# A change to a kernel

A Trainium2 kernel in raw Bass. Each change is traced through the code before it is run; then its result is given, and at the end why.

## The inputs

From the reference program:

~~~python
kernel_name = 'mk_flamingo_gated_d1_seqx_r4_f5b802'
~~~

The reference program's inputs, by name, type and shape:

~~~text
x: float32 [4, 512, 512]
ctx_512: float32 [4, 512, 128]
g_xattn: float32 [1]
g_ffn: float32 [1]
L0_xattn_Wq: float32 [128, 128]
L0_xattn_Wk: float32 [128, 128]
L0_xattn_gamma_raw: float32 []
L0_ffn_gate_w: float32 [8, 512]
L0_ffn_w1: float32 [8, 1024, 512]
L0_ffn_w2: float32 [8, 512, 1024]
L0_ffn_w3: float32 [8, 1024, 512]
~~~

## The kernel

This version passes the check below. Parts that the changes do not touch are left out, as marked.

~~~python
from contextlib import ExitStack
import concourse.bass as bass
from concourse import mybir
F32 = mybir.dt.float32
F32R = mybir.dt.float32r
BF16 = mybir.dt.bfloat16
I8 = mybir.dt.int8
I32 = mybir.dt.int32
U32 = mybir.dt.uint32
ALU = mybir.AluOpType
ACT = mybir.ActivationFunctionType
AX = mybir.AxisListType
P = 128
B, N, D = 4, 512, 512
TOKENS = B * N
TB = N // P
TILES = B * TB
HALF = TILES // 2
KTH = int(N * 0.3)
SIM_SCALE = 1.0 / (32.0 ** 0.5 * 4.0)
EPS = 1e-5
XBUFS = 3
SOON = 2
EARLY = 2
E, I = 8, 1024
DC = D // P
IC = I // P
COLS = 512
REGION = TOKENS + P
META = D
# ... lines 31 to 37 stand in the diff
BIG = 3.0e38
MOST_BLOCKS = 2 * TOKENS // P + E
def build(nc, x, ctxT, wq_rows, wk_rows, gateT, weights, gains, out):
    routed = nc.dram_tensor("routed", (E * REGION, ROW), F32).ap()
    x_tiles = x.rearrange("(b i p) d -> b p i d", p=P, i=TB)
    out_tiles = out[0:TOKENS, :].rearrange("(b i p) d -> b p i d", p=P, i=TB)
    w_groups = weights.rearrange("e p (q n) -> e q p n", q=GROUPS)
    stack = ExitStack()
    with stack:
        def sb(name, shape, dt=F32, on=stack):
            return on.enter_context(nc.sbuf_tensor(name, shape, dt))
        def sem(name):
            return stack.enter_context(nc.semaphore(name))
        raw = sb("raw", [P, GROUPS, OPS * OPW])
        w_hi = [sb(f"w{q}_hi", [P, OPS, OPW], F32R) for q in range(2)]
        w_lo = [sb(f"w{q}_lo", [P, OPS, OPW], F32R) for q in range(2)]
        ident = sb("ident", [P, P])
# ... lines 55 to 59 left out
        y_row = sb("y_row", [P, 1], I32)
        no_shift = sb("no_shift", [P, 1], I32)
        early_blocks = sb("early_blocks", [P, 1], I32)
# ... lines 63 to 75 stand in the diff
        gain_in = sb("gain_in", [P, 3], F32, part1)
# ... lines 77 to 83 stand in the diff
        rsqrt_pow = sb("rsqrt_pow", [P, TB], F32, part1)
        low = sb("low", [P, TILES, 2], F32, part1)
        high = sb("high", [P, TILES, 2], F32, part1)
        probe = [sb(f"probe{k}", [P, TILES, 2], F32, part1) for k in range(2)]
# ... lines 88 to 97 left out
        rank8 = sb("rank8", [P, TILES, 8], F32, part1)
        pick = sb("pick", [P, TILES, 8], F32, part1)
        thr = sb("thr", [P, TILES], F32, part1)
        settled = sb("settled", [P, 1], F32, part1)
# ... lines 102 to 108 stand in the diff
        ln_s = sb("ln_s", [P, B, TB], F32, part1)
        ln_o = sb("ln_o", [P, 2, B, TB], F32, part1)
        score = sb("score", [P, TB, E], F32, part1)
        best = sb("best", [P, TB, 8], F32, part1)
        best_at = sb("best_at", [P, TB, 8], U32, part1)
        best_f = sb("best_f", [P, TB, 2], F32, part1)
        lead = sb("lead", [P, TB, 2], F32, part1)
# ... lines 116 to 119 left out
        mask = sb("mask", [P, TB, E], BF16, part1)
        before = sb("before", [P, B + 1, E], BF16, part1)
# ... lines 122 to 140 left out
        act_g = sb("act_g", [P, 2, COLS])
        h = sb("h", [P, 2, COLS])
        y = sb("y", [P, D])
# ... lines 144 to 150 stand in the diff
        IN_WORK = (4096 + TB * ROW + 2 * D) // N
        masked = [work[:, N * k:N * (k + 1)] for k in range(IN_WORK)]
        masked += [rows_own[:, :, :].rearrange("p i n -> p (i n)")[:, N * k:N * (k + 1)] for k in range(TILES - IN_WORK)]
        below = [raw[:, 2, TB * D + 128 * k:TB * D + 128 * (k + 1)].bitcast(I8) for k in range(TILES)]
# ... lines 155 to 169 stand in the diff
        ctx_in = [sem(f"ctx_in{b}") for b in range(B)]
        x_in = [sem(f"x_in{k}") for k in range(XBUFS)]
        raw_in = [sem(f"raw_in{q}") for q in range(GROUPS)]
        raw_in_0 = [sem(f"raw_in_0_{q}") for q in range(GROUPS)]
        hi_in = [sem(f"hi_in{q}") for q in range(2)]
        consts = sem("consts")
        wqk_mm, wqk_set = sem("wqk_mm"), sem("wqk_set")
        qk_mm, qk_out, sim_mm, sim_out = sem("qk_mm"), sem("qk_out"), sem("sim_mm"), sem("sim_out")
        sim_moments, sd_set = sem("sim_moments"), sem("sd_set")
# ... lines 179 to 192 stand in the diff
        table_set, pool_step = sem("table_set"), sem("pool_step")
        hi_set = [sem(f"hi_set{q}") for q in range(GROUPS)]
        lo_set = [sem(f"lo_set{q}") for q in range(GROUPS)]
        xtile_free, y_out = sem("xtile_free"), sem("y_out")
        xtile_in, xT_mm, xhi_set, xT_set = sem("xtile_in"), sem("xT_mm"), sem("xhi_set"), sem("xT_set")
        gate_mm, piece_done = [sem("gate_mm0"), sem("gate_mm1")], [sem(f"piece_done{q}") for q in range(GROUPS)]
        silu_set, h_set = [sem("silu_set0"), sem("silu_set1")], [sem("h_set0"), sem("h_set1")]
        hT_mm, hhi_set = [sem("hT_mm0"), sem("hT_mm1")], [sem("hhi_set0"), sem("hhi_set1")]
        hT_set = [sem("hT_set0"), sem("hT_set1")]
        y_set, y_added = sem("y_set"), sem("y_added")
# ... lines 203 to 210 left out
        def _(sp):
            sp.dma_start(wq[:, :], wq_rows).then_inc(wqk_in, 16)
            sp.dma_start(wk[:, :], wk_rows).then_inc(wqk_in, 16)
            for b in range(B):
                sp.dma_start(ctx_sb[:, b, :], ctxT[:, b, :]).then_inc(ctx_in[b], 16)
# ... lines 216 to 223 stand in the diff
                sp.dma_start(out_tiles[b], xb[k][:, :, :]).then_inc(x1_stored[k], 16)
                if b + XBUFS < B:
                    sp.wait_ge(x1_stored[k], 16)
                    sp.wait_ge(rows_set, TB * (b + 1))
                    sp.dma_start(xb[k][:, :, :], x_tiles[b + XBUFS]).then_inc(x_in[k], 16)
# ... lines 229 to 232 left out
            def fill_up(e, done):
                at = entry(sp, 4, e, 0, E * REGION - P)
                sp.dma_start(routed[bass.ds(at, P), :], pad[:, :]).then_inc(done, 16)
# ... lines 236 to 266 left out
        def _(pool):
            nc.gpsimd.memset(half_pow[:, :], 0.5)
            nc.gpsimd.memset(rsqrt_pow[:, :], -0.5)
            nc.gpsimd.memset(ident[:, :], 0.0)
            nc.gpsimd.memset(no_shift[:, :], 0)
            nc.gpsimd.memset(upper[:, :], 1.0)
            nc.gpsimd.memset(ones_b[:, :], 1.0)
# ... lines 274 to 279 stand in the diff
            nc.gpsimd.iota(token_no[:, :], [[P, TILES]], 0, 1)
            pool.drain()
            nc.gpsimd.affine_select(out=ident[:, :], in_=ident[:, :], compare_op=ALU.not_equal, fill=1.0,
# ... lines 283 to 287 left out
            nc.gpsimd.memset(small[:, 0:1], 0.0).then_inc(consts, 1)
            pool.wait_ge(consts, 1)
            pool.dma_start(out[TOKENS:TOKENS + P, :], pad[:, 0:D]).then_inc(y_added, 16)
            for half in range(2):
# ... lines 292 to 315 stand in the diff
                    for k in range(2):
                        nc.gpsimd.indirect_dma_start(
                            routed, bass.IndirectOffsetOnAxis(ap=place_i[:, b, i, k:k + 1], axis=0),
                            rows[b][:, i, :], None, bounds_check=E * REGION - 1, oob_is_err=True,
# ... lines 320 to 345 stand in the diff
            pool.wait_ge(table_set, 1)
            pool.wait_ge(y_added, 16)
            for k in range(XBUFS):
                pool.wait_ge(x1_stored[k], 16 * len(range(k, B, XBUFS)))
# ... lines 350 to 358 left out
            with pool.Fori(0, E - 1) as e:
                for q in range(GROUPS):
                    pool.wait_ge(lo_set[q], OPS * e + OPS)
# ... lines 362 to 367 left out
        def _(pe):
            pe.wait_ge(wqk_in, 32)
            nc.tensor.matmul(bank[7][:, 0:P], wq[:, :], wk[:, :], start=True, stop=True).then_inc(wqk_mm, 1)
            def project(b):
                pe.wait_ge(ctx_in[b], 16)
                nc.tensor.matmul(bank[4 + b % 2][:, :], wqk[:, :], ctx_sb[:, b, :], start=True, stop=True).then_inc(qk_mm, 1)
# ... lines 374 to 376 left out
            for b in range(B):
                pe.wait_ge(qk_out, b + 1)
                for i in range(TB):
                    if b > 0:
                        pe.wait_ge(sim_out, TB * (b - 1) + i + 1)
# ... lines 382 to 440 stand in the diff
            def three(out_ap, hi, lo, hi_w, lo_w, start, stop):
                nc.tensor.matmul(out_ap, hi, hi_w, start=start, stop=False)
                nc.tensor.matmul(out_ap, lo, hi_w, start=False, stop=False)
                return nc.tensor.matmul(out_ap, hi, lo_w, start=False, stop=stop)
            def transpose_x(n):
                pe.wait_ge(xtile_in, n * 16)
                for c in range(DC):
                    last = nc.tensor.transpose(bank[X_BANK][:, c * P:(c + 1) * P], xtile[:, c * P:(c + 1) * P], ident[:, :])
                last.then_inc(xT_mm, 1)
            def first_layer(s, which, c):
                into = (GATE if which == 0 else UP)[s]
                cols = slice(which * COLS, (which + 1) * COLS)
                last = three(bank[into][:, :], xT_hi[:, c, :], xT_lo[:, c, :], w_hi[s][:, c, cols], w_lo[s][:, c, cols],
                             c == 0, c == DC - 1)
                if c == DC - 1 and which == 0:
                    last.then_inc(gate_mm[s], 1)
                return last
            def transpose_h(s):
                for c in range(DC):
                    last = nc.tensor.transpose(bank[H_BANK[s]][:, c * P:(c + 1) * P], h[:, s, c * P:(c + 1) * P], ident[:, :])
                last.then_inc(hT_mm[s], 1)
            def second_layer(chunks):
                for k in chunks:
                    s, cols = k // DC, slice(k % DC * P, (k % DC + 1) * P)
                    w_cols = slice(k % 2 * COLS, (k % 2 + 1) * COLS)
                    last = three(bank[Y_BANK][:, :], hT_hi[:, s, cols], hT_lo[:, s, cols], w_hi[2][:, k // 2, w_cols],
# ... lines 467 to 506 left out
        def _(act):
# ... lines 508 to 515 left out
            def projected(b):
# ... lines 517 to 519 left out
                nc.scalar.activation(QT[b % 2], bank[4 + b % 2][:, :], ACT.Copy).then_inc(qk_out, 1)
            def similar(b):
                for i in range(TB):
                    act.wait_ge(sim_mm, b * TB + i + 1)
                    nc.scalar.activation(S[:, b * TB + i, :], bank[i][:, :], ACT.Copy).then_inc(sim_out, 1)
            def count(half, k):
                act.wait_ge(probe_set[half], k + 1)
                for n in range(ON_VECTOR, HALF):
                    t = half * HALF + n
                    last = nc.scalar.activation(signs[half * (HALF - ON_VECTOR) + n - ON_VECTOR], S[:, t, :], ACT.Sign,
                                                bias=probe[k % 2][:, t, 0:1], scale=-1.0, accum_out=act_sum[:, t:t + 1])
                last.then_inc(act_counted[half], 1)
            projected(0)
            projected(1)
            similar(0)
            projected(2)
# ... lines 536 to 543 stand in the diff
                    count(0, k + 1)
            def count_masked(t):
                return nc.scalar.activation(below[t], masked[t], ACT.Sign, bias=small[:, 6:7], scale=1.0,
                                            accum_out=act_sum[:, t:t + 1])
# ... lines 548 to 604 stand in the diff
                act.wait_ge(xT_mm, n)
                nc.scalar.activation(xT_hi[:, :, :], bank[X_BANK][:, :].rearrange("p (c n) -> p c n", c=DC), ACT.Copy).then_inc(xhi_set, 1)
            def silu(s, nth):
                act.wait_ge(gate_mm[s], nth)
                nc.scalar.activation(act_g[:, s, :], bank[GATE[s]][:, :], ACT.Silu).then_inc(silu_set[s], 1)
            def h_high(s, nth):
                act.wait_ge(hT_mm[s], nth)
                nc.scalar.activation(hT_hi[:, s, :], bank[H_BANK[s]][:, :], ACT.Copy).then_inc(hhi_set[s], 1)
# ... lines 613 to 615 left out
            act.wait_ge(raw_in_0[2], 16)
# ... lines 617 to 621 left out
            with act.Fori(0, E) as e:
                change = entry(act, 2, e, 0, 1 << 20)
                arrived = act.snap(e * 16 + 16)
                with blocks(act, e) as g:
                    nth = act.snap(g + 1)
                    with act.If(g == change):
                        done = [act.snap(g * OPS + j + 1) for j in range(OPS)]
# ... lines 629 to 654 left out
        def _(dve):
            V = nc.vector
# ... lines 657 to 674 stand in the diff
                    V.bn_stats(sim_stats[:, b, i, :], S[:, TB * b + i, :])
            def sim_spread(half):
                dve.drain()
                for t in range(half * HALF, (half + 1) * HALF):
                    last = V.bn_aggr(sim_mv[:, t, :], sim_stats[:, t // TB, t % TB, :])
                last.then_inc(sim_moments, 1)
            V.memset(low[:, :, 1], 296.6)
            V.memset(high[:, :, 1], 58.9)
            def first_probes(half):
                ts = slice(half * HALF, (half + 1) * HALF)
                dve.wait_ge(sd_set, half + 1)
                V.scalar_tensor_tensor(probe[0][:, ts, 0], sim_sd[:, ts], 0.5, sim_mv[:, ts, 0], ALU.mult, ALU.add).then_inc(probe_set[half], 1)
# ... lines 687 to 692 stand in the diff
                    V.tensor_scalar(flags[n], S[:, t, :], probe[k % 2][:, t, 0:1], None, ALU.is_ge, ALU.add,
                                    accum_out=probe[k % 2][:, t, 1:2])
            def all_counts(half, k):
                dve.wait_ge(act_counted[half], k + 1)
# ... lines 697 to 709 left out
            def second_probes(half):
                ts = slice(half * HALF, (half + 1) * HALF)
                all_counts(half, 0)
                V.scalar_tensor_tensor(frac[:, :], probe[0][:, ts, 1], -AIM, slope[:, ts], ALU.add, ALU.mult)
                dve.drain()
                V.tensor_tensor(probe[1][:, ts, 0], probe[0][:, ts, 0], frac[:, :], ALU.add).then_inc(probe_set[half], 1)
                tighten(half, 0)
            def next_probes(half, k):
                ts = slice(half * HALF, (half + 1) * HALF)
                all_counts(half, k)
                tighten(half, k)
                V.tensor_tensor(span[:, :, :], low[:, ts, :], high[:, ts, :], ALU.subtract)
                dve.drain()
                V.reciprocal(inv[:, :], span[:, :, 1])
                dve.drain()
                V.scalar_tensor_tensor(frac[:, :], low[:, ts, 1], -AIM, inv[:, :], ALU.add, ALU.mult)
                dve.drain()
                V.scalar_tensor_tensor(frac[:, :], frac[:, :], 0.95, span[:, :, 0], ALU.min, ALU.mult)
# ... lines 728 to 752 stand in the diff
            V.tensor_tensor(c1, tanh_x, small[:, 1:2], ALU.subtract)
# ... lines 754 to 769 stand in the diff
            V.copy_predicated(last_probe[:, :, 0], in_window[:, :], high[:, :, 0])
            dve.drain()
            V.memset(small[:, 6:7], BIG / 4).then_inc(probe_final, 1)
            dve.drain()
            for pair in range(TILES // 4):
                tiles = range(pair * 4, pair * 4 + 4)
# ... lines 776 to 778 left out
                for t in tiles:
                    V.tensor_tensor(masked[t], masked[t], S[:, t, :], ALU.add).then_inc(masked_set, 1)
                dve.drain()
                for t in tiles:
                    V.max(top8[:, t, :], masked[t]).then_inc(top8_set, 1)
            dve.wait_ge(all_counted, 1)
# ... lines 785 to 813 left out
            V.memset(small[:, 3:4], 0.0).then_inc(thr_set, 1)
            dve.drain()
            def mask_A(b):
                dve.wait_ge(sig_set, b + 1)
                for i in range(TB):
                    t = b * TB + i
                    last = V.scalar_tensor_tensor(A[b % 2][:, i, :], S[:, t, :], thr[:, t:t + 1], A[b % 2][:, i, :],
                                                  ALU.is_ge, ALU.mult)
# ... lines 822 to 844 stand in the diff
                V.tensor_tensor(chosen[:, :, :, :], expert_no[:, :, :, :], best_f[:, :, :].unsqueeze(3).to_broadcast([P, TB, 2, E]), ALU.is_equal)
                dve.drain()
                V.tensor_tensor(mask[:, :, :], chosen[:, :, 0, :], chosen[:, :, 1, :], ALU.add)
                V.tensor_reduce(mask_sum[:, :], chosen[:, :, :, :].rearrange("p i k e -> p e (i k)"), AX.X, ALU.add)
                dve.drain()
                V.tensor_tensor(before[:, b + 1, :], before[:, b, :], mask_sum[:, :], ALU.add).then_inc(mask_set, 1)
# ... lines 851 to 886 left out
                    V.tensor_copy(table[0:1, :], table_f[0:1, :]).then_inc(table_set, 1)
                if b == SOON - 1:
# ... lines 889 to 911 stand in the diff
                V.tensor_copy(meta_next[:, :], xtile[:, META:META + E])
                V.tensor_copy(token_next[:, :], xtile[:, ROW - 1:ROW].bitcast(I32)).then_inc(xtile_free, 1)
                V.tensor_tensor(xT_lo[:, :, :], bank[X_BANK][:, :].rearrange("p (c n) -> p c n", c=DC), xT_hi[:, :, :].bitcast(F32),
                                ALU.subtract).then_inc(xT_set, 1)
# ... lines 916 to 920 left out
            def product(s, nth, ups):
                dve.wait_ge(silu_set[s], nth)
                dve.wait_ge(piece_done[s], ups)
                V.tensor_tensor(h[:, s, :], bank[UP[s]][:, :], act_g[:, s, :], ALU.mult).then_inc(h_set[s], 1)
# ... lines 925 to 989 left out
~~~

## The check

Each version is built for the chip and then run in the instruction-level simulator with its race detector on. The run must end, and the outputs must be finite and agree with the reference within bounds. A version can fail by a data race, a semaphore race, a deadlock, NaN or inf, wrong values, a read of memory that it has not written, or a refusal by the build. The simulator fills memory that was never written with NaN and refuses most reads of bytes that still belong to an earlier tile. The race detector takes semaphore waits and drains, with what follows from them, as order. Queue order serves between TensorE's matmuls and transposes, except in the row-tile case below; on another engine it does not order a compute instruction's write after an earlier compute instruction's read, whatever the distance. It also counts as data races, when nothing orders them, two engines on one PSUM bank and 32-partition quadrant, reads included; two matmuls from different row tiles of one tiling mode into one bank and quadrant; and two Pool instructions in which different Q7 cores both read or both write the same 16 partitions, the cores being counted from each operand's start partition. A wait on an engine's compute instruction covers its earlier compute instructions. Most reads of SBUF or PSUM bytes last written under another tensor's name are refused, padding included.

## Change 1, to the kernel above

~~~diff
--- before.py
+++ after.py
@@ -31,7 +31,7 @@
 ROW = D + E + 1
 GROUPS, OPS, OPW = 3, 4, 1024
 SEARCH = 4
-ON_VECTOR = 2
+ON_VECTOR = 3
 WINDOW = 8
 AIM = KTH - (WINDOW + 1) / 2
 NEWTON = 180.5
@@ -63,13 +63,19 @@
         table = sb("table", [1, 5 * E], I32)
         pad = sb("pad", [P, ROW])
         part1 = ExitStack()
-        S = sb("S", [P, TILES, N], F32, part1)
-        work = sb("work", [P, 4096 + TB * ROW + 2 * D], F32, part1)
+        front = sb("front", [P, TILES * N + 4096 + TB * ROW + 2 * D], F32, part1)
+        S = front[:, 0:TILES * N].rearrange("p (t n) -> p t n", n=N)
+        work = front[:, TILES * N:TILES * N + 4096 + TB * ROW + 2 * D]
         xb_own = sb("xb_own", [P, XBUFS - 1, TB, D], F32, part1)
         rows_own = sb("rows_own", [P, TB, ROW], F32, part1)
         wq = sb("wq", [P, P], F32, part1)
         wk = sb("wk", [P, P], F32, part1)
         gate_w = sb("gate_w", [P, DC, E], F32, part1)
+        gate_c = sb("gate_c", [P, DC, E], F32, part1)
+        row_sum = sb("row_sum", [P, TILES], F32, part1)
+        minus_mean = sb("minus_mean", [P, B, TB], F32, part1)
+        spread = sb("spread", [P, TILES], F32, part1)
+        gap = sb("gap", [P, TB], F32, part1)
         upper = sb("upper", [P, P], BF16, part1)
         ones_b = sb("ones_b", [P, P], BF16, part1)
         ones_f = sb("ones_f", [P, 1], F32, part1)
@@ -77,7 +83,6 @@
         gain = sb("gain", [P, 6], F32, part1)
         tanh_x, gamma, tanh_f, c1, c2, neg_c1 = (gain[:, k:k + 1] for k in range(6))
         small = sb("small", [P, 16], F32, part1)
-        sim_stats = sb("sim_stats", [P, B, TB, 6], F32, part1)
         sim_mv = sb("sim_mv", [P, TILES, 2], F32, part1)
         sim_sd = sb("sim_sd", [P, TILES], F32, part1)
         half_pow = sb("half_pow", [P, TILES], F32, part1)
@@ -102,7 +107,7 @@
         settled_i = sb("settled_i", [P, 1], I32, part1)
         max8 = sb("max8", [P, 8], F32, part1)
         ln_stats = sb("ln_stats", [P, TB, 6], F32, part1)
-        ln_mv = sb("ln_mv", [P, 2, B, TB, 2], F32, part1)
+        ln_mv = sb("ln_mv", [P, B, TB, 2], F32, part1)
         ln_v = sb("ln_v", [P, 2, B, TB], F32, part1)
         ln_r = sb("ln_r", [P, 2, B, TB], F32, part1)
         ln_m = sb("ln_m", [P, 2, B, TB], F32, part1)
@@ -144,7 +149,11 @@
         w_hi.append(sb("w2_hi", [P, OPS, OPW], F32R))
         w_lo.append(sb("w2_lo", [P, OPS, OPW], F32R))
         ctx_sb = work[:, 0:2048].rearrange("p (b n) -> p b n", b=B)
-        wqk = work[:, 4096 + TB * ROW:4096 + TB * ROW + P]
+        EARLY_AT = 4096 + TB * ROW
+        base_score = wk[:, :].rearrange("p (b i e) -> p b i e", b=B, e=E)
+        wqk = work[:, EARLY_AT:EARLY_AT + P]
+        ones = work[:, EARLY_AT + P:EARLY_AT + 2 * P]
+        sim_stats = work[:, EARLY_AT + 2 * P:EARLY_AT + 2 * P + 6 * TILES].rearrange("p (b i s) -> p b i s", b=B, s=6)
         QT = [work[:, 2048 + N * k:2048 + N * (k + 1)] for k in range(2)]
         flags = [work[:, 3072 + 256 * k:3328 + 256 * k].bitcast(BF16) for k in range(ON_VECTOR)]
         signs = [work[:, 3840 + 128 * k:3968 + 128 * k].bitcast(I8) for k in range(2 * (HALF - ON_VECTOR))]
@@ -155,15 +164,18 @@
         left_over = masked[TILES - 1]
         A = [work[:, 2048 * k:2048 * (k + 1)].rearrange("p (i n) -> p i n", i=TB) for k in range(2)]
         rows = [rows_own, work[:, 4096:4096 + TB * ROW].rearrange("p (i n) -> p i n", i=TB),
-                S[:, :, :].rearrange("p t n -> p (t n)")[:, TILES * N - TB * ROW:].rearrange("p (i n) -> p i n", i=TB), rows_own]
-        xfT = [work[:, 4096 + TB * ROW + D * k:4096 + TB * ROW + D * (k + 1)] for k in range(2)]
+                front[:, 3 * TB * N:3 * TB * N + TB * ROW].rearrange("p (i n) -> p i n", i=TB), rows_own]
+        even = [S[:, TB * k:TB * (k + 1), :] for k in (0, 1, 2, 1)]
+        xfT = [[raw[:, 1, D * k:D * (k + 1)] for k in range(2)]] * XBUFS + [[work[:, EARLY_AT + D * k:EARLY_AT + D * (k + 1)] for k in range(2)]]
         xb = [xb_own[:, k, :, :] for k in range(XBUFS - 1)] + [raw[:, 2, 0:TB * D].rearrange("p (i n) -> p i n", i=TB)]
         bank = [stack.enter_context(nc.psum_tensor(f"bank{k}", [P, COLS], F32)) for k in range(8)]
         GATE, UP, Y_BANK, X_BANK = (0, 2), (1, 3), 7, 6
         H_BANK = (4, 5)
-        scores_ps = bank[6][:, 0:TB * E].rearrange("p (i e) -> p i e", e=E)
-        rank_ps = bank[7][:, 0:TB * E].rearrange("p (i e) -> p i e", e=E)
-        early_ps = bank[7][:, TB * E:TB * E + 1]
+        scores_ps = bank[6][:, 128:128 + TILES * E].rearrange("p (b i e) -> p b i e", b=B, e=E)
+        base_ps = bank[7][:, 128:128 + TILES * E].rearrange("p (b i e) -> p b i e", b=B, e=E)
+        gate_ps = bank[6][:, 64:64 + E]
+        rank_ps = bank[5][:, 0:TB * E].rearrange("p (i e) -> p i e", e=E)
+        early_ps = bank[5][:, TB * E:TB * E + 1]
         total_ps = bank[0][:, 0:E]
         settled_ps = bank[6][0:1, 64:65]
         wqk_in, gate_in, gain_in_s = sem("wqk_in"), sem("gate_in"), sem("gain_in_s")
@@ -179,14 +191,16 @@
         probe_set = [sem("probe_set0"), sem("probe_set1")]
         act_counted = [sem("act_counted0"), sem("act_counted1")]
         probe_final, masked_set = sem("probe_final"), sem("masked_set")
-        top8_set, all_counted = sem("top8_set"), sem("all_counted")
+        top8_set, half_counted, all_counted = sem("top8_set"), sem("half_counted"), sem("all_counted")
         settled_set, settled_mm, thr_set = sem("settled_set"), sem("settled_mm"), sem("thr_set")
         gains_act, gains_set = sem("gains_act"), sem("gains_set")
-        ln1_stats, ln2_stats, base_set = sem("ln1_stats"), sem("ln2_stats"), sem("base_set")
+        ln1_stats, base_set = sem("ln1_stats"), sem("base_set")
         ln1_set, ln2_set, pads_in = sem("ln1_set"), sem("ln2_set"), sem("pads_in")
         sig_set, A_set, AA_mm, x1_set = sem("sig_set"), sem("A_set"), sem("AA_mm"), sem("x1_set")
         x1_stored = [sem(f"x1_stored{k}") for k in range(XBUFS)]
         rows_set, xfT_mm, xfT_out, scores_mm = sem("rows_set"), sem("xfT_mm"), sem("xfT_out"), sem("scores_mm")
+        gate_sums, gate_set, base_mm, base_out, even_out = sem("gate_sums"), sem("gate_set"), sem("base_mm"), sem("base_out"), sem("even_out")
+        ones_set, mean_set, spread_set = sem("ones_set"), sem("mean_set"), sem("spread_set")
         lead_set, share_set, mask_set, rank_mm = sem("lead_set"), sem("share_set"), sem("mask_set"), sem("rank_mm")
         place_set, routed_in, total_mm = sem("place_set"), [sem(f"routed_in{b}") for b in range(B)], sem("total_mm")
         early_set, first_pads_in = sem("early_set"), sem("first_pads_in")
@@ -216,8 +230,9 @@
             for b in range(XBUFS):
                 sp.dma_start(xb[b][:, :, :], x_tiles[b]).then_inc(x_in[b], 16)
             sp.dma_start(gate_w[:, :, :], gateT).then_inc(gate_in, 16)
-            for q in range(2):
-                sp.dma_start(raw[:, q, :], w_groups[0, q]).then_inc(raw_in_0[q], 16)
+            sp.dma_start(raw[:, 0, :], w_groups[0, 0]).then_inc(raw_in_0[0], 16)
+            sp.wait_ge(base_mm, TB * XBUFS)
+            sp.dma_start(raw[:, 1, :], w_groups[0, 1]).then_inc(raw_in_0[1], 16)
             for b in range(B):
                 k = b % XBUFS
                 sp.wait_ge(x1_set, TB * (b + 1))
@@ -274,6 +289,7 @@
             nc.gpsimd.memset(ones_f[:, :], 1.0)
             nc.gpsimd.memset(pad[:, :], 0.0)
             nc.gpsimd.memset(before[:, 0, :], 0.0)
+            nc.gpsimd.memset(ones, 1.0).then_inc(ones_set, 1)
             nc.gpsimd.iota(rank8[:, :, :], [[0, TILES], [1, 8]], 1, 0, allow_small_or_imprecise_dtypes=True)
             nc.gpsimd.iota(expert_no[:, :, :, :], [[0, 2 * TB], [1, E]], 0, 0, allow_small_or_imprecise_dtypes=True)
             nc.gpsimd.iota(region_row[:, :, :], [[0, TB], [REGION, E]], 0, 0, allow_small_or_imprecise_dtypes=True)
@@ -292,24 +308,25 @@
                 ts = slice(half * HALF, (half + 1) * HALF)
                 pool.wait_ge(sim_moments, half + 1)
                 nc.gpsimd.tensor_tensor(sim_sd[:, ts], sim_mv[:, ts, 1], half_pow[:, ts], ALU.pow).then_inc(sd_set, 1)
-                if half == 0:
-                    pool.wait_ge(x_in[1], 16)
-                    for q in range(2):
-                        pool.dma_start(w_hi[q][:, :, :].rearrange("p j n -> p (j n)"), w_groups[0, q]).then_inc(hi_in[q], 16)
+            for q in range(2):
+                pool.dma_start(w_hi[q][:, :, :].rearrange("p j n -> p (j n)"), w_groups[0, q]).then_inc(hi_in[q], 16)
             steps = [0]
             def then(instruction):
                 steps[0] += 1
                 instruction.then_inc(pool_step, 1)
                 pool.wait_ge(pool_step, steps[0])
-            def scales(k, b, stats, done):
-                pool.wait_ge(stats, b + 1)
-                then(nc.gpsimd.tensor_scalar(ln_v[:, k, b, :], ln_mv[:, k, b, :, 1], EPS, 1.0, ALU.add, ALU.mult))
-                then(nc.gpsimd.tensor_tensor(ln_r[:, k, b, :], ln_v[:, k, b, :], rsqrt_pow[:, :], ALU.pow))
-                then(nc.gpsimd.tensor_tensor(ln_m[:, k, b, :], ln_r[:, k, b, :], ln_mv[:, k, b, :, 0], ALU.mult))
-                if k == 0:
-                    nc.gpsimd.tensor_scalar(ln_s[:, b, :], ln_r[:, k, b, :], c1, 1.0, ALU.mult, ALU.add)
-                nc.gpsimd.tensor_scalar(ln_o[:, k, b, :], ln_m[:, k, b, :], neg_c1 if k == 0 else -1.0, 1.0,
-                                        ALU.mult, ALU.mult).then_inc(done, 1)
+            def base_scales(b):
+                pool.wait_ge(ln1_stats, b + 1)
+                then(nc.gpsimd.tensor_scalar(ln_v[:, 0, b, :], ln_mv[:, b, :, 1], EPS, 1.0, ALU.add, ALU.mult))
+                then(nc.gpsimd.tensor_tensor(ln_r[:, 0, b, :], ln_v[:, 0, b, :], rsqrt_pow[:, :], ALU.pow))
+                then(nc.gpsimd.tensor_tensor(ln_m[:, 0, b, :], ln_r[:, 0, b, :], ln_mv[:, b, :, 0], ALU.mult))
+                nc.gpsimd.tensor_scalar(ln_s[:, b, :], ln_r[:, 0, b, :], c1, 1.0, ALU.mult, ALU.add)
+                nc.gpsimd.tensor_scalar(ln_o[:, 0, b, :], ln_m[:, 0, b, :], neg_c1, 1.0, ALU.mult, ALU.mult).then_inc(ln1_set, 1)
+            def row_scales(b):
+                pool.wait_ge(spread_set, b + 1)
+                then(nc.gpsimd.tensor_scalar(ln_v[:, 1, b, :], spread[:, TB * b:TB * (b + 1)], 1.0 / D, EPS, ALU.mult, ALU.add))
+                then(nc.gpsimd.tensor_tensor(ln_r[:, 1, b, :], ln_v[:, 1, b, :], rsqrt_pow[:, :], ALU.pow))
+                nc.gpsimd.tensor_tensor(ln_o[:, 1, b, :], ln_r[:, 1, b, :], minus_mean[:, b, :], ALU.mult).then_inc(ln2_set, 1)
             def route(b, tiles):
                 pool.wait_ge(place_set, b + 1)
                 for i in tiles:
@@ -320,26 +337,19 @@
                         ).then_inc(routed_in[b], 16)
             pool.wait_ge(gains_set, 1)
             for b in range(EARLY):
-                scales(0, b, ln1_stats, ln1_set)
+                base_scales(b)
                 pool.drain()
                 for i in range(TB):
                     nc.gpsimd.tensor_scalar(xb[b][:, i, :], xb[b][:, i, :], ln_s[:, b, i:i + 1],
                                             ln_o[:, 0, b, i:i + 1], ALU.mult, ALU.add).then_inc(base_set, 1)
-            for q in range(2):
-                pool.wait_ge(hi_in[q], 16)
-                pool.wait_ge(raw_in_0[q], 16)
-                for j in range(OPS):
-                    nc.gpsimd.tensor_tensor(w_lo[q][:, j, :], raw[:, q, j * OPW:(j + 1) * OPW], w_hi[q][:, j, :].bitcast(F32),
-                                            ALU.subtract).then_inc(lo_set[q], 1)
-            scales(0, 2, ln1_stats, ln1_set)
-            scales(1, 0, ln2_stats, ln2_set)
-            scales(1, 1, ln2_stats, ln2_set)
+            base_scales(2)
+            row_scales(0)
+            row_scales(1)
             route(0, range(TB))
-            scales(0, 3, ln1_stats, ln1_set)
-            scales(1, 2, ln2_stats, ln2_set)
-            route(1, range(TB // 2))
-            scales(1, 3, ln2_stats, ln2_set)
-            route(1, range(TB // 2, TB))
+            base_scales(3)
+            row_scales(2)
+            route(1, range(TB))
+            row_scales(3)
             route(2, range(TB))
             route(3, range(TB))
             pool.wait_ge(xT_set, 2)
@@ -382,59 +392,74 @@
                     nc.tensor.matmul(bank[i][:, :], QT[b % 2][:, i * P:(i + 1) * P], ctx_sb[:, b, :], start=True, stop=True).then_inc(sim_mm, 1)
                 if b + 2 < B:
                     project(b + 2)
+            pe.wait_ge(gate_in, 16)
+            pe.wait_ge(ones_set, 1)
+            for c in range(DC):
+                last = nc.tensor.matmul(gate_ps, ones, gate_w[:, c, :], start=(c == 0), stop=(c == DC - 1))
+            last.then_inc(gate_sums, 1)
+            def base_scores(b):
+                def transpose_tile(i):
+                    pe.wait_ge(base_set, TB * b + i + 1)
+                    if TB * b + i >= 1:
+                        pe.wait_ge(xfT_out, TB * b + i)
+                    for c in range(DC):
+                        last = nc.tensor.transpose(bank[4][:, c * P:(c + 1) * P], xb[b % XBUFS][:, i, c * P:(c + 1) * P], ident[:, :])
+                    last.then_inc(xfT_mm, 1)
+                transpose_tile(0)
+                for i in range(TB):
+                    if i + 1 < TB:
+                        transpose_tile(i + 1)
+                    pe.wait_ge(xfT_out, TB * b + i + 1)
+                    for c in range(DC):
+                        last = nc.tensor.matmul(base_ps[:, b, i, :], xfT[b][i % 2][:, c * P:(c + 1) * P], gate_c[:, c, :],
+                                                start=(c == 0), stop=(c == DC - 1))
+                    last.then_inc(base_mm, 1)
+            pe.wait_ge(consts, 1)
+            pe.wait_ge(gate_set, 1)
+            for b in range(XBUFS):
+                base_scores(b)
             pe.wait_ge(settled_set, 1)
-            pe.wait_ge(consts, 1)
             nc.tensor.matmul(settled_ps, ones_f[:, :], settled[:, :], start=True, stop=True).then_inc(settled_mm, 1)
-            def add_transposed(b, tiles):
+            def add_transposed(b):
                 At = A[b % 2]
                 pe.wait_ge(A_set, b + 1)
-                for i in tiles:
+                for i in range(TB):
                     if b > 0:
-                        pe.wait_ge(x1_set, TB * (b - 1) + i + 1)
+                        pe.wait_ge(even_out, TB * (b - 1) + i + 1)
                     nc.tensor.matmul(bank[i][:, :], ident[:, :], At[:, i, :], start=True, stop=False)
                     for j in range(TB):
                         last = nc.tensor.matmul(bank[i][:, j * P:(j + 1) * P], At[:, j, i * P:(i + 1) * P],
                                                 ident[:, :], start=False, stop=(j == TB - 1))
                     last.then_inc(AA_mm, 1)
-            def scores(b):
-                if b == 0:
-                    pe.wait_ge(gate_in, 16)
-                def transpose_tile(i):
-                    pe.wait_ge(rows_set, TB * b + i + 1)
-                    if TB * b + i >= 2:
-                        pe.wait_ge(xfT_out, TB * b + i - 1)
+            def even_scores(b):
+                pe.wait_ge(even_out, TB * (b + 1))
+                for i in range(TB):
                     for c in range(DC):
-                        last = nc.tensor.transpose(bank[4 + i % 2][:, c * P:(c + 1) * P], rows[b][:, i, c * P:(c + 1) * P], ident[:, :])
-                    last.then_inc(xfT_mm, 1)
-                transpose_tile(0)
-                for i in range(TB):
-                    if i + 1 < TB:
-                        transpose_tile(i + 1)
-                    pe.wait_ge(xfT_out, TB * b + i + 1)
-                    for c in range(DC):
-                        last = nc.tensor.matmul(scores_ps[:, i, :], xfT[i % 2][:, c * P:(c + 1) * P], gate_w[:, c, :],
+                        last = nc.tensor.matmul(scores_ps[:, b, i, :], even[b][:, c, i * P:(i + 1) * P], gate_c[:, c, :],
                                                 start=(c == 0), stop=(c == DC - 1))
-                    last.then_inc(scores_mm, 1)
+                last.then_inc(scores_mm, 1)
             def ranks(b):
                 pe.wait_ge(mask_set, b + 1)
-                for i in range(TB):
-                    nc.tensor.matmul(rank_ps[:, i, :], upper[:, :], mask[:, i, :], start=True, stop=False)
-                    for j in range(i):
-                        nc.tensor.matmul(rank_ps[:, i, :], ones_b[:, :], mask[:, j, :], start=False, stop=False)
-                    last = nc.tensor.matmul(rank_ps[:, i, :], ones_b[:, :], before[:, b, :], start=False, stop=True)
+                nc.tensor.matmul(rank_ps, upper[:, :], mask[:, :, :], start=True, stop=False)
+                for j in range(TB - 1):
+                    nc.tensor.matmul(rank_ps[:, j + 1:, :], ones_b[:, :], mask[:, j:j + 1, :].to_broadcast([P, TB - 1 - j, E]),
+                                     start=False, stop=False)
+                last = nc.tensor.matmul(rank_ps, ones_b[:, :], before[:, b:b + 1, :].to_broadcast([P, TB, E]), start=False, stop=True)
                 if b == SOON - 1:
                     last = nc.tensor.matmul(early_ps, ones_b[:, :], before[:, b + 1, 0:1], start=True, stop=True)
                 last.then_inc(rank_mm, 1)
-            add_transposed(0, range(TB))
-            add_transposed(1, range(TB))
-            scores(0)
-            for b in range(1, B):
-                if b + 1 < B:
-                    add_transposed(b + 1, range(TB // 2))
-                ranks(b - 1)
-                if b + 1 < B:
-                    add_transposed(b + 1, range(TB // 2, TB))
-                scores(b)
+            add_transposed(0)
+            add_transposed(1)
+            even_scores(0)
+            add_transposed(2)
+            even_scores(1)
+            ranks(0)
+            add_transposed(3)
+            ranks(1)
+            even_scores(2)
+            base_scores(3)
+            even_scores(3)
+            ranks(2)
             pe.wait_ge(mask_set, B)
             nc.tensor.matmul(total_ps, ones_b[:, :], before[:, B, :], start=True, stop=True).then_inc(total_mm, 1)
             ranks(B - 1)
@@ -536,8 +561,8 @@
             similar(1)
             projected(3)
             similar(2)
+            similar(3)
             count(0, 0)
-            similar(3)
             for k in range(SEARCH):
                 count(1, k)
                 if k + 1 < SEARCH:
@@ -548,57 +573,85 @@
             def split_high(q, steps):
                 for j in steps:
                     nc.scalar.activation(w_hi[q][:, j, :], raw[:, q, j * OPW:(j + 1) * OPW], ACT.Copy).then_inc(hi_set[q], 1)
-            act.wait_ge(probe_final, 1)
-            for t in range(TILES):
-                act.wait_ge(masked_set, t + 1)
-                last = count_masked(t)
-            last.then_inc(all_counted, 1)
+            def xfT_copies(b):
+                for i in range(TB):
+                    act.wait_ge(xfT_mm, TB * b + i + 1)
+                    if TB * b + i >= 2:
+                        act.wait_ge(base_mm, TB * b + i - 1)
+                    nc.scalar.activation(xfT[b][i % 2], bank[4][:, :], ACT.Copy).then_inc(xfT_out, 1)
+                act.wait_ge(base_mm, TB * (b + 1))
+                nc.scalar.activation(base_score[:, b, :, :], base_ps[:, b, :, :], ACT.Copy).then_inc(base_out, 1)
+            def late_base(b):
+                act.wait_ge(ln1_set, b + 1)
+                for i in range(TB):
+                    nc.scalar.activation(xb[b % XBUFS][:, i, :], xb[b % XBUFS][:, i, :], ACT.Identity,
+                                         bias=ln_o[:, 0, b, i:i + 1], scale=ln_s[:, b, i:i + 1]).then_inc(base_set, 1)
             def sigmoids(b):
                 if b >= 2:
                     act.wait_ge(AA_mm, TB * (b - 1))
                 act.wait_ge(top8_set, TILES // 2)
-                act.wait_ge(all_counted, 1)
                 nc.scalar.activation(A[b % 2], S[:, b * TB:(b + 1) * TB, :], ACT.Sigmoid, scale=SIM_SCALE).then_inc(sig_set, 1)
-            def xfT_copies(b):
-                for i in range(TB):
-                    act.wait_ge(xfT_mm, TB * b + i + 1)
-                    if TB * b + i >= 2:
-                        act.wait_ge(scores_mm, TB * b + i - 1)
-                    nc.scalar.activation(xfT[i % 2], bank[4 + i % 2][:, :], ACT.Copy).then_inc(xfT_out, 1)
-            def normal_rows(b):
-                act.wait_ge(ln2_set, b + 1)
-                if b < 2:
-                    act.wait_ge(thr_set, 1)
+            def even_rows(b):
+                if b == 3:
+                    act.wait_ge(scores_mm, 2)
+                    act.wait_ge(x1_set, 2 * TB)
+                for i in range(TB):
+                    act.wait_ge(AA_mm, TB * b + i + 1)
+                    nc.scalar.activation(even[b][:, i, :], bank[i][:, :], ACT.Copy, scale=c2).then_inc(even_out, 1)
+            def spreads(b):
+                act.wait_ge(mean_set, b + 1)
                 if b == 2:
                     act.wait_ge(A_set, B)
                 if b == 3:
                     act.wait_ge(routed_in[0], 16 * 2 * TB)
                 for i in range(TB):
+                    t = TB * b + i
+                    last = nc.scalar.activation(rows[b][:, i, 0:D], xb[b % XBUFS][:, i, :], ACT.Square, bias=minus_mean[:, b, i:i + 1],
+                                                scale=1.0, accum_out=spread[:, t:t + 1])
+                last.then_inc(spread_set, 1)
+            def normal_rows(b):
+                act.wait_ge(ln2_set, b + 1)
+                for i in range(TB):
                     nc.scalar.activation(rows[b][:, i, 0:D], xb[b % XBUFS][:, i, :], ACT.Identity, bias=ln_o[:, 1, b, i:i + 1],
                                          scale=ln_r[:, 1, b, i:i + 1]).then_inc(rows_set, 1)
-            def late_base(b):
-                act.wait_ge(ln1_set, b + 1)
-                for i in range(TB):
-                    nc.scalar.activation(xb[b % XBUFS][:, i, :], xb[b % XBUFS][:, i, :], ACT.Identity,
-                                         bias=ln_o[:, 0, b, i:i + 1], scale=ln_s[:, b, i:i + 1]).then_inc(base_set, 1)
             def shares(b):
                 act.wait_ge(lead_set, b + 1)
                 nc.scalar.activation(share[:, :, :], lead[:, :, :], ACT.Sigmoid).then_inc(share_set, 1)
-            sigmoids(0)
-            sigmoids(1)
+            xfT_copies(0)
+            xfT_copies(1)
+            late_base(2)
+            xfT_copies(2)
+            act.wait_ge(probe_final, 1)
+            for t in range(TILES):
+                if t == 3 * TB:
+                    act.wait_ge(half_counted, 1)
+                    sigmoids(0)
+                    sigmoids(1)
+                act.wait_ge(masked_set, t + 1)
+                last = count_masked(t)
+                if t == TILES // 2 - 1:
+                    last.then_inc(half_counted, 1)
+            last.then_inc(all_counted, 1)
+            even_rows(0)
             sigmoids(2)
+            spreads(0)
+            even_rows(1)
             normal_rows(0)
-            xfT_copies(0)
-            for b in range(1, B):
-                if b + 2 < B:
-                    sigmoids(b + 2)
-                shares(b - 1)
-                normal_rows(b)
-                xfT_copies(b)
-                if b == 1:
-                    late_base(2)
-                    late_base(3)
-            shares(B - 1)
+            sigmoids(3)
+            spreads(1)
+            shares(0)
+            even_rows(2)
+            normal_rows(1)
+            late_base(3)
+            xfT_copies(3)
+            spreads(2)
+            shares(1)
+            even_rows(3)
+            normal_rows(2)
+            spreads(3)
+            shares(2)
+            normal_rows(3)
+            shares(3)
             nc.scalar.preload_act_table(ACT.Silu)
             act.wait_ge(total_mm, 1)
             def x_high(n):
@@ -657,18 +710,16 @@
             def row_moments(b, tiles):
                 for i in tiles:
                     V.bn_stats(ln_stats[:, i, :], xb[b % XBUFS][:, i, :])
-            def aggregate(k, b, done):
-                dve.drain()
-                for i in range(TB):
-                    last = V.bn_aggr(ln_mv[:, k, b, i, :], ln_stats[:, i, :])
-                last.then_inc(done, 1)
-                dve.drain()
-            def stats(k, b, done):
-                row_moments(b, range(TB))
-                aggregate(k, b, done)
+            def aggregate(b):
+                dve.drain()
+                for i in range(TB):
+                    last = V.bn_aggr(ln_mv[:, b, i, :], ln_stats[:, i, :])
+                last.then_inc(ln1_stats, 1)
+                dve.drain()
             def x_stats(b):
                 dve.wait_ge(x_in[b % XBUFS], 16 * (b // XBUFS + 1))
-                stats(0, b, ln1_stats)
+                row_moments(b, range(TB))
+                aggregate(b)
             def sim_rows(b):
                 for i in range(TB):
                     dve.wait_ge(sim_out, TB * b + i + 1)
@@ -687,6 +738,7 @@
                 V.scalar_tensor_tensor(low[:, ts, 0], sim_sd[:, ts], -0.2, sim_mv[:, ts, 0], ALU.mult, ALU.add)
                 V.scalar_tensor_tensor(high[:, ts, 0], sim_sd[:, ts], 1.2, sim_mv[:, ts, 0], ALU.mult, ALU.add)
                 V.tensor_scalar(slope[:, ts], sim_sd[:, ts], 1.0 / NEWTON, None, ALU.mult)
+                dve.drain()
             def flag(half, k):
                 for n in range(ON_VECTOR):
                     t = half * HALF + n
@@ -728,25 +780,6 @@
                 dve.drain()
                 V.tensor_tensor(probe[(k + 1) % 2][:, ts, 0], low[:, ts, 0], frac[:, :], ALU.subtract).then_inc(probe_set[half], 1)
                 dve.drain()
-            sim_rows(0)
-            sim_rows(1)
-            sim_spread(0)
-            dve.wait_ge(x_in[0], 16)
-            row_moments(0, range(2))
-            first_probes(0)
-            row_moments(0, range(2, TB))
-            aggregate(0, 0, ln1_stats)
-            flag(0, 0)
-            sim_rows(2)
-            second_probes(0)
-            sim_rows(3)
-            sim_spread(1)
-            dve.wait_ge(x_in[1], 16)
-            row_moments(1, range(2))
-            first_probes(1)
-            row_moments(1, range(2, TB))
-            aggregate(0, 1, ln1_stats)
-            flag(1, 0)
             dve.wait_ge(gains_act, 1)
             V.tensor_tensor(small[:, 1:2], tanh_x, gamma, ALU.mult)
             dve.drain()
@@ -754,16 +787,34 @@
             V.tensor_scalar(c2, small[:, 1:2], 0.5, None, ALU.mult)
             dve.drain()
             V.tensor_scalar(neg_c1, c1, -1.0, None, ALU.mult).then_inc(gains_set, 1)
+            sim_rows(0)
+            sim_rows(1)
+            sim_spread(0)
+            dve.wait_ge(x_in[0], 16)
+            row_moments(0, range(2))
+            first_probes(0)
+            sim_rows(2)
+            flag(0, 0)
+            sim_rows(3)
+            sim_spread(1)
+            row_moments(0, range(2, TB))
+            aggregate(0)
+            first_probes(1)
+            second_probes(0)
+            dve.wait_ge(x_in[1], 16)
+            flag(1, 0)
             second_probes(1)
-            flag(0, 1)
-            next_probes(0, 1)
-            flag(1, 1)
-            next_probes(1, 1)
-            x_stats(2)
-            for k in range(2, SEARCH):
+            x_stats(1)
+            for k in range(1, SEARCH):
                 for half in range(2):
                     flag(half, k)
                     next_probes(half, k)
+                    if k == 1 and half == 0:
+                        x_stats(2)
+                    if k == 1 and half == 1:
+                        dve.wait_ge(gate_sums, 1)
+                        V.scalar_tensor_tensor(gate_c[:, :, :], gate_ps.unsqueeze(1).to_broadcast([P, DC, E]), -1.0 / D,
+                                               gate_w[:, :, :], ALU.mult, ALU.add).then_inc(gate_set, 1)
             V.tensor_scalar(in_window[:, :], high[:, :, 1], float(KTH - WINDOW), None, ALU.is_ge)
             dve.drain()
             last_probe = probe[SEARCH % 2]
@@ -822,23 +873,39 @@
                 last.then_inc(A_set, 1)
             def x1(b):
                 for i in range(TB):
-                    dve.wait_ge(AA_mm, TB * b + i + 1)
-                    dve.wait_ge(base_set, TB * b + i + 1)
-                    V.scalar_tensor_tensor(xb[b % XBUFS][:, i, :], bank[i][:, :], c2, xb[b % XBUFS][:, i, :],
-                                           ALU.mult, ALU.add).then_inc(x1_set, 1)
-                dve.drain()
-                stats(1, b, ln2_stats)
+                    t = TB * b + i
+                    dve.wait_ge(even_out, t + 1)
+                    dve.wait_ge(xfT_mm, t + 1)
+                    V.scalar_tensor_tensor(xb[b % XBUFS][:, i, :], even[b][:, i, :], 1.0, xb[b % XBUFS][:, i, :],
+                                           ALU.mult, ALU.add, accum_out=row_sum[:, t:t + 1]).then_inc(x1_set, 1)
+                dve.drain()
+                V.tensor_scalar(minus_mean[:, b, :], row_sum[:, TB * b:TB * (b + 1)], -1.0 / D, None, ALU.mult).then_inc(mean_set, 1)
+            def split_low(q, done, steps):
+                for j in steps:
+                    dve.wait_ge(hi_set[q], done * OPS + j + 1)
+                    V.tensor_tensor(w_lo[q][:, j, :], raw[:, q, j * OPW:(j + 1) * OPW], w_hi[q][:, j, :].bitcast(F32),
+                                    ALU.subtract).then_inc(lo_set[q], 1)
+            def first_low(q, steps):
+                dve.wait_ge(hi_in[q], 16)
+                dve.wait_ge(raw_in_0[q], 16)
+                for j in steps:
+                    V.tensor_tensor(w_lo[q][:, j, :], raw[:, q, j * OPW:(j + 1) * OPW], w_hi[q][:, j, :].bitcast(F32),
+                                    ALU.subtract).then_inc(lo_set[q], 1)
             def choose(b):
-                dve.wait_ge(scores_mm, TB * (b + 1))
-                V.tensor_copy(score[:, :, :], scores_ps)
+                dve.wait_ge(scores_mm, b + 1)
+                dve.wait_ge(base_out, b + 1)
+                V.tensor_tensor(score[:, :, :], scores_ps[:, b, :, :], base_score[:, b, :, :], ALU.add)
                 dve.drain()
                 for i in range(TB):
                     V.max(best[:, i, :], score[:, i, :])
                 dve.drain()
                 for i in range(TB):
                     V.max_index(best_at[:, i, :], best[:, i, :], score[:, i, :])
-                V.tensor_tensor(lead[:, :, 0], best[:, :, 0], best[:, :, 1], ALU.subtract)
-                V.tensor_tensor(lead[:, :, 1], best[:, :, 1], best[:, :, 0], ALU.subtract).then_inc(lead_set, 1)
+                V.tensor_tensor(gap[:, :], best[:, :, 0], best[:, :, 1], ALU.subtract)
+                dve.drain()
+                dve.wait_ge(ln2_set, b + 1)
+                V.tensor_tensor(lead[:, :, 0], gap[:, :], ln_r[:, 1, b, :], ALU.mult)
+                V.scalar_tensor_tensor(lead[:, :, 1], gap[:, :], -1.0, ln_r[:, 1, b, :], ALU.mult, ALU.mult).then_inc(lead_set, 1)
                 dve.drain()
                 V.tensor_copy(best_f[:, :, :], best_at[:, :, 0:2])
                 dve.drain()
@@ -889,23 +956,23 @@
                     V.tensor_copy(early_i[:, :], early_ps)
                     dve.drain()
                     V.tensor_single_scalar(early_blocks[:, :], early_i[:, :], 7, ALU.logical_shift_right).then_inc(early_set, 1)
-            def split_low(q, done, steps):
-                for j in steps:
-                    dve.wait_ge(hi_set[q], done * OPS + j + 1)
-                    V.tensor_tensor(w_lo[q][:, j, :], raw[:, q, j * OPW:(j + 1) * OPW], w_hi[q][:, j, :].bitcast(F32),
-                                    ALU.subtract).then_inc(lo_set[q], 1)
             mask_A(0)
             mask_A(1)
+            first_low(0, range(2))
             x1(0)
             mask_A(2)
             x1(1)
+            first_low(0, range(2, OPS))
             choose(0)
+            mask_A(3)
+            x1(2)
             x_stats(3)
-            mask_A(3)
-            for b in range(2, B):
-                x1(b)
-                choose(b - 1)
-            choose(B - 1)
+            choose(1)
+            x1(3)
+            choose(2)
+            first_low(1, range(2))
+            choose(3)
+            first_low(1, range(2, OPS))
             V.memset(small[:, 5:6], 0.0).then_inc(y_out, 1)
             def x_low(n):
                 dve.wait_ge(xhi_set, n)
~~~

### Trace

1. Hunks in order.
- `ON_VECTOR` 2 to 3: `flags`, `signs`.
- `S` and `work` become views of `front`; new `gate_c`, `row_sum`, `minus_mean`, `spread`, `gap`; `sim_stats` moves into `work`; `ln_mv` loses an axis.
- New views: `base_score` over `wk`, `ones`, `even` over S groups 0, 1, 2, 1, `rows[2]` at `front` word 6144, `xfT` on `raw[:, 1]` (b 0..2) or `work` (b 3).
- PSUM: `scores_ps`, `gate_ps` in bank 6; `base_ps` in bank 7; `rank_ps`, `early_ps` in bank 5.
- New semaphores.
- SP: the `raw[:, 1]` load waits `base_mm`. Pool: `ones`, later `w_hi` loads, `base_scales`, `row_scales`; `w_lo` split moves to DVE.
- PE: gate sums, `base_scores`, `even_scores`, broadcast `ranks`.
- ACT: `xfT_copies`, `even_rows`, `spreads`, `half_counted`.
- DVE: new order, `gate_c`, `x1` with `accum_out`, `first_low`, `choose`.

2. Layout. ROW = 521, TB*ROW = 2084, EARLY_AT = 6180, `work` has 7204 words, IN_WORK = 14. `flags` cover 3072..3839 and the ten `signs` 3840..5119, disjoint. `wqk` is 6180..6307, `ones` 6308..6435, `sim_stats` 6436..6531. `masked[12]` is 6144..6655, over all three. `rows[2]` is `front` 6144..8227: S tiles 12..15 and 36 words of `A[0]`. SBUF growth is about 64 words.

3. Do flags overwrite `QT` or signs early? `flags` start at 3072, past `QT[1]` (2560..3071). `flag(0, 0)` reads `probe[0]` after the new `dve.drain()` in `first_probes`, which orders it.

4. Is `ones` overwritten while PE reads it? `masked[12]` is written after DVE's `dve.wait_ge(gate_sums, 1)`. `sim_stats` is read before the drains of the search. Both close.

5. Bank 6. `gate_ps` is columns 64..71, written by PE, read by DVE after `gate_sums`. `settled_ps` (column 64) is written after `pe.wait_ge(gate_set, 1)`. `even_scores(1)` writes bank 6 while `choose(0)` may read it? `even_scores(1)` waits `even_out >= 8` only. `even_rows(1)` on ACT follows `spreads(0)`, which waits `mean_set >= 1`, raised in `x1(0)`. `choose(0)` comes later on DVE: after `mask_A(2)`, `x1(1)`, `first_low(0, ...)`. Before `even_scores(1)` PE runs `add_transposed(2)`, which waits `A_set >= 3` (from `mask_A(2)`, also before `choose(0)`) and `even_out` 5..8. So PE knows DVE only up to `mask_A(2)`.

6. The other direction. `choose(0)` waits `scores_mm >= 1` and `base_out >= 1`, then `V.tensor_tensor(score, scores_ps[:, 0], base_score[:, 0], ALU.add)`. Earlier waits: `x1(1)` waits `even_out` 5..8 and `xfT_mm` 5..8. `even_out = 8` carries `AA_mm >= 8`, which is `add_transposed(1)`, before `even_scores(1)`. DVE therefore has no knowledge of `even_scores(1)` finishing (`scores_mm = 2`), and PE has no wait on DVE's read. DVE reads bank 6 columns 128..159 on all 128 partitions; PE writes columns 160..191 of bank 6 on all 128 partitions. The Trainium skill, "PSUM — Partial Sum Buffer", states that two engines on one bank and quadrant collide even at disjoint columns. The pair is unordered on every schedule. In the passing code `ranks(b - 1)`, with `pe.wait_ge(mask_set, b)`, stood before `scores(b)`; now `even_scores(1)` precedes `ranks(0)`. This is a PSUM bank race.

7. Later batches. `even_scores(2)` follows `ranks(1)`, which waits `mask_set >= 2`, raised after the read in `choose(1)`; ordered. `even_scores(3)` precedes `ranks(2)`. Its waits: `base_scores(3)` needs `base_set` 13..16 and `xfT_out` 13..16; `even_out >= 16` comes from `even_rows(3)`, after `shares(1)` (`lead_set >= 2`, `choose(1)`). `choose(2)` follows `x1(3)` and waits `scores_mm >= 3` only. A second unordered pair on bank 6.

8. Is an earlier fault met in bank 7? `base_scores(b)`: `transpose_tile(0)` waits `xfT_out >= 4b`; matmul i waits `xfT_out >= 4b+i+1`. ACT reads `base_ps[:, 0]` at the end of `xfT_copies(0)` after `base_mm >= 4`. PE's first matmul for b = 1 waits `xfT_out >= 5`, raised by the ACT copy that follows the `base_score` copy; a wait on an engine's compute instruction covers its earlier compute instructions, so the order holds. Likewise b = 2 with 9 and b = 3 with 13. `wk` was last read by the first matmul, covered by `base_mm`.

9. Bank 4. Transpose t waits `xfT_out >= t`, the copy of the previous tile; copy t waits `xfT_mm >= t+1`. The first transpose follows sim matmuls of b = 3 that waited `qk_out >= 4`, covering ACT's reads of banks 4 and 5. Copy t into `xfT[b][i % 2]` waits `base_mm >= t-1`, the matmul of tile t-2 on the same slot. For t = 1: transpose 1 waits `xfT_out >= 1`, copy 0 needs `xfT_mm >= 1`; no cycle. SP loads `raw[:, 1]` after `base_mm >= 12`, past all readers for b 0..2.

10. Deadlock in the early phase? Pool: `base_scales(0)` waits `ln1_stats >= 1` and `gains_set`, both from DVE before the search ends. PE waits `gate_set`, raised at k = 1. ACT reaches `xfT_copies(0)` after `count(1, 3)`, whose `probe_set` needs only DVE. `late_base(2)` needs `ln1_set >= 3`, from `x_stats(2)`; `base_set` 9..12 follows Pool's 1..8 because `base_scales(2)` is issued after them. `masked_set` does not depend on PE. No cycle among the printed lines. The source of `gains_act` is left out.

11. `sigmoids(0)`, `sigmoids(1)` at t = 12 write `A[0]`, `A[1]` = `masked[0..7]`. ACT's own reads are closed by `half_counted` (raised at t = 7), DVE's `max` reads by `top8_set >= 8`. `even_rows(0)` overwrites S group 0 after `AA_mm`, which carries `A_set >= 1` and `sig_set >= 1`. `even_rows(3)` waits `scores_mm >= 2` and `x1_set >= 8`, the two readers of `even[1]`.

12. `x1(b)` waits `xfT_mm >= t+1`, closing PE's read of `xb`. `spreads(2)` waits `A_set >= 4`, carrying `AA_mm >= 12` through `sigmoids`: `sigmoids(3)` waits `AA_mm >= 8` only, a correction; `even_rows(2)` before `spreads(2)` waits `AA_mm >= 12`, which closes the 36 words of `A[0]`. `xfT[3]` overlaps `masked[12..13]`, long read, and `rows[1]` ends at 6179.

13. Bank 5: the lines of `choose` that read `rank_ps` are left out. The broadcast moving operands in `ranks` have step 0; the Trainium skill does not say whether the build accepts them.

14. Weighing. The unordered pair of step 6, PE's `even_scores(1)` writes against DVE's read of `scores_ps[:, 0]` in bank 6, follows from printed lines and holds on every schedule; step 7 repeats it for batches 2 and 3. The waits of `choose` before the read are printed in full. A refusal of the broadcast operands is possible but not shown. The forecast is a data race on PSUM bank 6.

Verdict before the run: it fails with a data race (chance of passing: 6 in 100).

### Result

The version failed with a data race.

~~~text
PsumBankConflict: PSUM bank conflict (core 0): PE WRITE(bank6) and the earlier DVE READ(bank6) both use PSUM bank 6, partitions 0-31, and nothing orders them: the earlier instruction is DVE instruction #254 and engine PE is only synchronized with DVE instructions through #246.
Prior Instruction I-2014 : DVE TensorTensor wait:S[base_out]>=1 out=[dt.float32@score_set:[[32, 128], [1, 32]]] in=[dt.float32@bank6_set+128:[[512, 128], [1, 32]], dt.float32@wk_set:[[128, 128], [1, 32]]] op=AluOpType.add 
Current Instruction I-819 :  PE Matmult wait:S[even_out]>=8 out=[dt.float32@bank6_set+160:[[512, 128], [1, 8]]] in=[dt.float32@gate_c_set:[[32, 128], [1, 8]], dt.float32@front_set+2048:[[15396, 128], [1, 128]]] start_tensor_calc=True stop_tensor_calc=False tile_size=(128, 128) tile_position=(0, 0) 
~~~

## Trying a fix

Step 6 found it: DVE #254 is `choose(0)`'s add reading bank 6, the Matmult at column 160 is `even_scores(1)`, and PE knows DVE only through #246. PE must wait for that read. A `lead_set` wait in `even_scores` also mends step 7's pair.

~~~diff
--- before.py
+++ after.py
@@ -434,4 +434,6 @@
             def even_scores(b):
                 pe.wait_ge(even_out, TB * (b + 1))
+                if b > 0:
+                    pe.wait_ge(lead_set, b)
                 for i in range(TB):
                     for c in range(DC):
~~~

`lead_set` is raised in `choose(b - 1)` after the add that reads bank 6, so each later `even_scores` write is ordered. The risk is a cycle: that increment needs `scores_mm`, `base_out` and `ln2_set` at b, none of which rests on `even_scores(b)`, and it precedes the choice's mask and therefore its ranks. `ranks(0)` and `ranks(2)` still follow. A fault hidden behind this one, perhaps in left-out lines, remains the larger risk. Chance of passing: 80 in 100.

The patched version passed the check.

The pass confirms that the `lead_set` wait closes the pair of the message and starts no deadlock; step 7's pair was never run unordered by itself, and the patched version was not run on a chip. The patch cures the race, but `lead_set` comes later than the read: PE also waits for the `max` steps and `ln2_set`, which the race does not require. At b = 2 it is redundant, as `ranks(1)` already waits `mask_set >= 2`.

## Why change 1 failed

The deciding rule, two engines unordered on one bank and quadrant even at disjoint columns, comes from the check and from the Trainium skill, "PSUM — Partial Sum Buffer". Before the change, the `mask_set >= b` wait of `ranks(b - 1)` stood ahead of `scores(b)` and covered the previous read.

On a chip, an overlap raises `PSUM_COLLISION` and the read can return wrong scores (not run).

The trace in hindsight. Steps 5 and 6 decided it. False steps:
Step 2, "growth is about 64 words": 84 words are added, 96 + 32 removed, net 44 fewer.
Step 7, "waits `scores_mm >= 3` only": it also waits `base_out >= 3`; the pair stays unordered, though the failing run stopped before it.
Step 10, "`masked_set` does not depend on PE": DVE passes `dve.wait_ge(gate_sums, 1)` first.
Step 10, "whose `probe_set` needs only DVE": `count(1, 3)` needs `probe_set[1] >= 4`, raised in `next_probes(1, 2)`, after that same wait on PE, after `sd_set` from Pool and after `act_counted` from ACT; there is still no cycle, since `gate_sums` waits on none of the counts.
Step 13's doubt is settled: the build accepted the broadcast operands, and the patched version passed with them. Steps 10 (`gains_act`) and 13 (`rank_ps` readers) rested on left-out lines; the patched version met no deadlock or race there.

To carry over. When per-batch results are packed into disjoint columns of one PSUM bank, or TensorE calls are reordered, check that the matmuls of batch b + 1 and the other engine's read of batch b are ordered, whichever comes first, by a wait or by what follows from one, or that they use different banks or different 32-partition quadrants.
